# A change to a kernel

A Trainium2 kernel in raw Bass. Each change is traced through the code before it is run; then its result is given, and at the end why.

## The inputs

The reference program's inputs, by name, type and shape:

~~~text
L0_attn_x: float32 [16, 256, 128]
L0_attn_A_log: float32 [128, 16]
L0_attn_D_param: float32 [128]
L0_attn_W_bc: float32 [128, 32]
L0_attn_W_dt: float32 [128, 64]
L0_attn_W_dtproj: float32 [64, 128]
L0_attn_b_dtproj: float32 [128]
L0_ffn_gate_w: float32 [8, 128]
L0_ffn_w1: float32 [8, 128, 512]
L0_ffn_b1: float32 [8, 512]
L0_ffn_w2: float32 [8, 512, 128]
L0_ffn_b2: float32 [8, 128]
L1_attn_W_Q: float32 [128, 128]
L1_attn_W_K: float32 [128, 128]
L1_attn_W_V: float32 [128, 128]
L1_ffn_gamma: float32 [128]
L1_ffn_beta: float32 [128]
L1_ffn_Wg: float32 [8, 128]
L1_ffn_bg: float32 [8]
L1_ffn_W1: float32 [8, 512, 128]
L1_ffn_b1: float32 [8, 512]
L1_ffn_W2: float32 [8, 128, 512]
L1_ffn_b2: float32 [8, 128]
~~~

## The kernel

This version passes the check below. Parts that the changes do not touch are left out, as marked.

~~~python
from contextlib import ExitStack
import concourse.bass as bass
from concourse import mybir
ALU = mybir.AluOpType
ACT = mybir.ActivationFunctionType
AX_X = mybir.AxisListType.X
F32, F16, BF16 = mybir.dt.float32, mybir.dt.float16, mybir.dt.bfloat16
I32, U32 = mybir.dt.int32, mybir.dt.uint32
P = 128
SEQ, SLEN, D = 16, 256, 128
NTOK = SEQ * SLEN
TILES = NTOK // P
GROUPS = 8
TG = TILES // GROUPS
GC = TG * P
NS = 16
RANK = 64
NE = 8
HID = 512
HC = HID // P
HEADS, HD = 16, 8
LN_EPS = 1e-5
TOP_EPS = (1e-9, 1e-8)
BLOCKS = 72
TICKS = ((0, 7, 10, 11, 11, 11, 11, 11), (9,) * GROUPS)
LATE = 6
WINDOW = 4
CR = 4
PR = 4
SUMLAG = 3
FETCHED = 3
BPG = 9
QKV = 2
EXPS = 7
DRAIN = 7
BACK = 4
FR = 3
DOWN = 4
XIN = 4
XR = 8
RR = 4
AHEAD = 4
PAIRS = 2 * TILES
CHUNK = 8
CHUNKS = PAIRS // CHUNK
POOL_HIGH = (1, 4, 6)
assert BLOCKS >= 2 * TILES + NE - 1 and all(sum(t) == BLOCKS for t in TICKS) and BLOCKS % XR == 0 and XR % 2 == 0 and BLOCKS % RR == 0
CLOSE = sum(TICKS[0][:-1]) + NS
class Steps:
    def __init__(self, eng, sem):
        self.eng, self.sem, self.n = eng, sem, 0
    def done(self, ins):
        ins.then_inc(self.sem, 1)
        self.n += 1
    def wait(self):
        self.eng.wait_ge(self.sem, self.n)
    def seq(self, ins):
        self.done(ins)
        self.wait()
def build(nc, a, out):
    ctx = ExitStack()
    with ctx:
        def sb(name, shape, dt=F32):
            return ctx.enter_context(nc.sbuf_tensor(name, shape, dt))
        def ps(name, shape, dt=F32):
            return ctx.enter_context(nc.psum_tensor(name, shape, dt))
        def sem(name):
            return ctx.enter_context(nc.semaphore(name))
        def dram(name, shape, dt):
            return nc.dram_tensor(name, shape, dt, kind="Internal").ap()
        rows_dram = [dram(f"rows{l}", [NTOK, 2 * D], F16) for l in range(2)]
        NRES = 2 * NTOK
# ... lines 73 to 75 left out
        xT = sb("xT", [P, NTOK])
        big = sb("big", [P, NTOK])
# ... lines 78 to 86 left out
        b1_parts = sb("b1_parts", [P, P], F16)
        chosen = sb("chosen", [P, 2 * NE * HC], F16)
        rows = sb("rows", [P, 2, TG, 2 * D], F16)
# ... lines 90 to 93 left out
        b1 = sb("b1", [P, 2 * 2 * NE * HC])
        idf = sb("idf", [P, P])
# ... lines 96 to 98 left out
        ones = sb("ones", [P, P], BF16)
        pick = sb("pick", [96, 2 * NS], BF16)
        wbc = sb("wbc", [P, P])
        wdt = sb("wdt", [P, RANK])
        wdp = sb("wdp", [RANK, D])
        gate = sb("gate", [P, 2, NE])
        wqkv = sb("wqkv", [P, 3 * D])
        gb = sb("gb", [P, 2, D])
        cols = sb("cols", [P, 2 + NS])
        avec = sb("avec", [P, NS])
        bgate = sb("bgate", [P, NE])
        stats = sb("stats", [P, TILES, 6])
        mean = sb("mean", [P, TILES])
        vare = sb("vare", [P, TILES])
        rstd = sb("rstd", [P, TILES])
        ntmp = sb("ntmp", [P, TILES])
        logits = sb("logits", [P, TILES, NE])
# ... lines 116 to 119 left out
        topw = sb("topw", [P, 2, TILES])
# ... lines 121 to 123 left out
        pb = ps("pb", [P, 4, GC])
        ph = ps("ph", [P, 2, HID])
        px = ps("px", [P, 2 * GC], F16)
        po = ps("po", [P, GC])
# ... lines 128 to 130 left out
        s_b1T, s_b1h, s_b1p, s_b2p = sem("s_b1T"), sem("s_b1h"), sem("s_b1p"), sem("s_b2p")
# ... lines 132 to 139 left out
        s_back = [sem(f"s_back{i}") for i in range(BACK)]
        s_out = sem("s_out")
        s_pool = sem("s_pool")
        s_act = sem("s_act")
        s_dve = sem("s_dve")
        s_const = sem("s_const")
        s_aexp = sem("s_aexp")
        s_avec = sem("s_avec")
        s_whi, s_wlo = sem("s_whi"), sem("s_wlo")
        s_var, s_rstd = sem("s_var"), sem("s_rstd")
        s_xn = sem("s_xn")
        s_xnT = sem("s_xnT")
        s_xT = sem("s_xT")
        s_lg = sem("s_lg")
        s_bc, s_parts = sem("s_bc"), sem("s_parts")
        s_low, s_lowout = sem("s_low"), sem("s_lowout")
# ... lines 156 to 161 left out
        s_topw = sem("s_topw")
# ... lines 163 to 172 left out
        s_yT, s_yTT = sem("s_yT"), sem("s_yTT")
        s_att = sem("s_att")
        s_xr, s_xrout = sem("s_xr"), sem("s_xrout")
        s_l1, s_gelu = sem("s_l1"), sem("s_gelu")
        s_l2, s_res = sem("s_l2"), sem("s_res")
        s_x1 = sem("s_x1")
        s_add = sem("s_add")
        s_norm = sem("s_norm")
        s_xf, s_gb = sem("s_xf"), sem("s_gb")
        s_qkv, s_v = sem("s_qkv"), sem("s_v")
        s_qks, s_qke = sem("s_qks"), sem("s_qke")
        s_tran = sem("s_tran")
        block = ctx.enter_context(nc.Block())
# ... lines 186 to 190 left out
        var2, rstd2, tmp2 = (stats[:, :, :].rearrange("p t c -> p (t c)")[:, i * TILES:(i + 1) * TILES] for i in range(3))
# ... lines 192 to 197 left out
        tmp_a, tmp_b = (arena[:, 2 * HID + k * GC:2 * HID + (k + 1) * GC] for k in range(2))
# ... lines 199 to 202 left out
        x_all = x[:, :, :].rearrange("p t c -> p (t c)")
        xf = big[:, :].rearrange("p (t c) -> p t c", t=TILES)
        logits_all = logits[:, :, :].rearrange("p t k -> p (t k)")
        low = res[:, :, :].rearrange("p r c -> p (r c)")[0:RANK, 0:GC]
        product = decay_all.rearrange("p (k t c) -> p k t c", k=2, t=TG)
        py = pb[:, 3, :]
        c_stage = xrow[:, :, :].rearrange("p r c -> p (r c)").bitcast(F32).rearrange("p (k c) -> p k c", k=2)
        SMALL = 20
        def group(g):
            return bass.ds(g * GC, GC)
        def tile(g, t):
            return bass.ds(g * GC + t * P, P)
        def col(i):
            return bass.ds(i, 1)
        def ticks_of(l, g):
            return range(sum(TICKS[l][:g]), sum(TICKS[l][:g + 1]))
        def inverted_at(c):
            return 3 + 2 * c
        def po_of(l, b):
            return pb[:, 3, 0:D] if l == 1 and b % 2 else po[:, 0:D]
        def turned(par):
            return ph[:, 0, :] if par else py
        def xfT(par):
            return tmp_b if par else tmp_a
        def logs(g):
            return tmp_b if g % 2 else tmp_a
        def results(l, i):
            return big[:, i * GC:(i + 1) * GC] if l else decay[:, i, :]
        def highs(e, c):
            for i in range(CHUNK):
                q = c * CHUNK + i
                ins = e.tensor_scalar(high_one[:, c % 2, i, :], count_h[:, 0:BLOCKS], at_f[:, 1, q:q + 1],
                                      float(P * (q + 1)), ALU.is_equal, ALU.mult)
            return ins
        def block_at(tick, lag):
            b = tick - lag
            return b if 0 <= b < BLOCKS else None
        def c_row(at):
            return c_ring[:, at % CR - 2, :] if at % CR >= 2 else work[:, at % CR, :]
        def product_row(at):
            return work[:, 2 + at % PR, :]
        def tick_at(g, n):
            if g == GROUPS - 1:
                return CLOSE - NS + n
            first = LATE if g == 1 else 0
            here = ticks_of(0, g)
            for i, tick in enumerate(here):
                if n == first + (2 * i + 1) * (NS - first) // (2 * len(here)):
                    return tick
            return None
        def experts_of(e):
            values = {}
            def of(b):
                if b not in values:
                    values[b] = e.value_load(eid[0:1, col(b)], min_val=0, max_val=NE - 1)
                return values[b]
            return of
        @block.sync
        def _(e):
# ... lines 262 to 269 left out
                      (cols[:, 1:2], a["D_param"]), (cols[:, 2:2 + NS], a["A_log"]),
                                            (bgate[:, :], a["bg"].to_broadcast([P, NE]))]
            small += [(b1[:, (2 * k + l) * NE * HC:(2 * k + l + 1) * NE * HC], a[f"b1_{l}"])
                      for k in range(2) for l in range(2)]
            small += [(b2_raw[64 * k + l * NE:64 * k + (l + 1) * NE, :], a[f"b2_{l}"].rearrange("o (n d) -> (o n) d", n=NE))
                      for k in range(2) for l in range(2)]
            assert len(small) == SMALL
            for dst, src in small:
                e.dma_start(dst, src).then_inc(s_small, 16)
            def experts(i):
                l, n = i // NE, i % NE
                if i >= 8:
                    e.wait_ge(s_wlo, i - 7)
                e.dma_start(stage[:, i % 8, 0:HID], a[f"w1_{l}"][n]).then_inc(s_stage[i % 8], 16)
            for i in range(8):
                experts(i)
            def second(l):
                for n in range(0, NE, 2):
                    at = (l * NE + n) * HID
                    e.dma_start(w2f[:, at:at + 2 * HID].rearrange("p (n h) -> p n h", n=2),
                                a[f"w2_{l}"][n:n + 2].rearrange("n p h -> p n h")).then_inc(s_w2, 16)
            second(0)
            for dst, src in ((wqkv[:, :], a["wqkv"]), (gb[:, 0, :], a["gamma"].to_broadcast([P, D])),
                             (gb[:, 1, :], a["beta"].to_broadcast([P, D]))):
                e.dma_start(dst, src).then_inc(s_late, 16)
            for l in range(2):
                for g in range(GROUPS):
# ... lines 297 to 299 left out
                    if l == 0:
                        e.wait_ge(s_cT, g + 1)
                        e.dma_start(c_dram[:, group(g)], c_stage[112:128, g % 2, :]).then_inc(s_cst[g % 2], 16)
                        experts(8 + g)
                for k in range(2):
                    e.wait_ge(s_rout[k], 16 * (GROUPS // 2) * (l + 1))
                if l == 0:
                    second(1)
                    for k in range(2):
                        e.wait_ge(s_cst[k], 16 * GROUPS // 2)
                    e.wait_ge(s_topw, 1)
                    for g in range(GROUPS):
                        for n in range(NS):
# ... lines 313 to 360 left out
            def rows_low(l, g):
                e.wait_ge(s_rhi, l * GROUPS + g + 1)
                hi, lo = (rows[:, g % 2, :, k * D:(k + 1) * D] for k in range(2))
                e.tensor_tensor(lo, (xf if l else xn)[:, g * TG:(g + 1) * TG, :], hi, ALU.subtract).then_inc(s_rlo, 1)
# ... lines 365 to 385 left out
                def indices_in(l):
                    for k in range(2):
                        e.wait_ge(s_rout[k], 16 * (GROUPS // 2) * (l + 1))
                    e.wait_ge(s_idx, l + 1)
                def fetch(b):
                    at = l * BLOCKS + b
                    if at >= XR:
                        e.wait_ge(s_xr, (at - XR) // 2 + 1)
                    e.indirect_dma_start(xrow[:, b % XR, :], None, rows_dram[l],
                                         bass.IndirectOffsetOnAxis(row_of[:, b:b + 1], 0)).then_inc(s_row[b % XR], 16)
                def send(b):
                    e.wait_ge(s_res, l * BLOCKS + b + 1)
                    e.indirect_dma_start(res_dram[l], bass.IndirectOffsetOnAxis(pair_of[:, b:b + 1], 0),
                                         res[:, b % RR, :], None, bounds_check=NRES - 1,
                                         oob_is_err=False).then_inc(s_sent[b % RR], 16)
                def blocks_tick(tick):
                    if tick + AHEAD < BLOCKS:
                        fetch(tick + AHEAD)
                    if (b := block_at(tick, DOWN + 2)) is not None:
                        send(b)
                def weigh(at):
                    e.wait_ge(s_c[at % CR], 16 * (at // CR + 1))
                    e.wait_ge(s_scan, at + 1 + NS)
                    e.tensor_tensor(product_row(at), product_row(at), c_row(at), ALU.mult).then_inc(s_prod, 1)
# ... lines 410 to 423 left out
        @block.scalar
        def _(e):
            st = Steps(e, s_act)
            e.sem_inc(s_v, 1)
            e.wait_ge(s_small, 16 * SMALL)
            e.activation(avec[:, :], cols[:, 2:2 + NS], ACT.Exp).then_inc(s_aexp, 1)
            def rstd_of(n):
                e.wait_ge(s_var, n)
                st.seq(e.activation(ntmp[:, :], vare[:, :], ACT.Ln))
                e.activation(rstd[:, :], ntmp[:, :], ACT.Exp, scale=-0.5).then_inc(s_rstd, 1)
            def gate_exp(n):
                e.wait_ge(s_expin, n)
                e.activation(logits_all, logits_all, ACT.Exp).then_inc(s_expout, 1)
            rstd_of(1)
            def channels_out(g):
                e.wait_ge(s_xnT, g + 1)
                e.copy(xT[:, group(g)], py).then_inc(s_xT, 1)
            def low_out(g):
                e.wait_ge(s_low, g + 1)
                if g > 0:
                    e.wait_ge(s_pre, g)
                e.copy(low, pb[0:RANK, 2, :]).then_inc(s_lowout, 1)
            def c_out(g):
                e.wait_ge(s_bc, g + 1)
                if g >= 2:
                    e.wait_ge(s_cst[g % 2], 16 * (g // 2))
                e.copy(c_stage[96:128, g % 2, :], pb[96:128, 1, :]).then_inc(s_cT, 1)
            def softplus(g):
                e.wait_ge(s_pre, g + 1)
                if g >= 2:
                    e.wait_ge(s_delta, g)
                e.activation(logs(g), ph[:, 0, :], ACT.Abs, bias=cols[:, 0:1]).then_inc(s_abs, 1)
                if g % 2:
                    e.wait_ge(s_abs, g + 1)
                    for k in (g - 1, g):
                        st.done(e.activation(logs(k), logs(k), ACT.Exp, scale=-1.0))
                    st.wait()
                    for k in (g - 1, g):
                        e.activation(logs(k), logs(k), ACT.Ln, bias=1.0).then_inc(s_soft, 1)
            def weights_high(i):
                e.wait_ge(s_stage[i % 8], 32 if i >= NE else 16)
                sl = slice(i * HID, (i + 1) * HID)
                e.copy(w1h[:, sl], stage[:, i % 8, 0:HID]).then_inc(s_whi, 1)
            def rows_high(l, g):
                if l == 0:
                    e.wait_ge(s_xn, g + 1)
                else:
                    e.wait_ge(s_gb, g + 1)
                if g >= 2:
                    e.wait_ge(s_rout[g % 2], 16 * (g // 2 + l * GROUPS // 2))
                e.copy(rows[:, g % 2, :, 0:D], (xf if l else xn)[:, g * TG:(g + 1) * TG, :]).then_inc(s_rhi, 1)
# ... lines 475 to 487 left out
            def table_for(function):
                st.seq(e.activation(table[:, :], avec[0:1, 0:1], function))
            def decay_of(g, n):
                e.wait_ge(s_scan, g * NS + (n + 1))
                inner = [v.rearrange("p (s t) -> p s t", t=SLEN)[:, :, 1:SLEN] for v in (decay[:, n, :], big[:, group(g)])]
                e.activation(inner[0], inner[1], ACT.Exp, scale=avec[:, n:n + 1]).then_inc(s_a, 1)
            def block_in(l, b):
                pair = (l * BLOCKS + b) // 2
                e.wait_ge(s_xr, pair + 1)
                if pair >= 2:
                    e.wait_ge(s_l1, 2 * pair - 2)
                e.copy(xrT[:, pair % 2, :], px[:, 0:4 * D]).then_inc(s_xrout, 1)
            def block_gelu(l, b):
                at = l * BLOCKS + b
                e.wait_ge(s_l1, at + 1)
                if at >= FR:
                    e.wait_ge(s_l2, at - FR + 1)
                e.activation(hid_f[:, b % FR, :], ph[:, b % 2, :], ACT.Gelu).then_inc(s_gelu, 1)
            def block_out(l, b):
                at = l * BLOCKS + b
                e.wait_ge(s_l2, at + 1)
                e.wait_ge(s_sent[b % RR], 16 * (at // RR))
                e.copy(res[:, b % RR, :], po_of(l, b)).then_inc(s_res, 1)
            def blocks_tick(l, tick):
                if l == 1 and (b := block_at(tick, DOWN + 1)) is not None:
                    block_out(l, b)
                if (b := block_at(tick, 0)) is not None and b % 2 == 0:
                    block_in(l, b)
                if (b := block_at(tick, 2)) is not None:
                    block_gelu(l, b)
            def scan_group(g, due):
                for n in range(NS):
                    if (tick := tick_at(g, n)) is not None:
                        blocks_tick(0, tick)
                    if n % WINDOW == 0 and 0 < g * NS + n <= (GROUPS - 1) * NS:
                        due.extend(range(g * NS + n - WINDOW, g * NS + n))
                    if due and (tick is None or tick % 2 == 0):
                        for at in due:
                            decay_of(at // NS + 1, at % NS)
                        due.clear()
                        if g > 0:
                            table_for(ACT.Gelu)
                if g == GROUPS - 1:
                    for tick in range(CLOSE, BLOCKS + DRAIN):
                        blocks_tick(0, tick)
            e.wait_ge(s_wlo, 2 * NE)
            e.wait_ge(s_avec, 1)
            for n in range(NS):
                decay_of(0, n)
            due = []
            for g in range(GROUPS):
                scan_group(g, due)
            rstd_of(2)
            def normalise(g):
                for t in range(TG):
                    ins = e.activation(work_all[:, tile(g, t)], x_all[:, tile(g, t)], ACT.Identity,
                                       bias=ntmp[:, col(g * TG + t)], scale=rstd[:, col(g * TG + t)])
                ins.then_inc(s_xn, 1)
            e.wait_ge(s_norm, 1)
            normalise(0)
            normalise(1)
            e.wait_ge(s_var, 3)
            st.seq(e.activation(tmp2, var2, ACT.Ln))
            e.activation(rstd2, tmp2, ACT.Exp, scale=-0.5).then_inc(s_rstd, 1)
            for pair in range(0, GROUPS // 2 - 1):
                for par in range(2):
                    g = pair * 2 + par
                    e.wait_ge(s_xnT, g + (GROUPS + 1))
                    e.copy(xT[:, group(g)], turned(par)).then_inc(s_xT, 1)
                    normalise(g + 2)
            for g in range(GROUPS - 2, GROUPS):
                e.wait_ge(s_xnT, g + (GROUPS + 1))
                e.copy(xT[:, group(g)], turned(g % 2)).then_inc(s_xT, 1)
            for pair in range(0, GROUPS // 2):
                for par in range(2):
                    g = pair * 2 + par
                    rows_high(1, g)
                    e.wait_ge(s_xnT, g + (2 * GROUPS + 1))
                    e.wait_ge(s_lg, g + (GROUPS - 1))
                    e.copy(xfT(par), turned(par)).then_inc(s_xT, 1)
            gate_exp(2)
            def v_out(g):
                e.wait_ge(s_qkv, g + 2)
                if g >= 2:
                    e.wait_ge(s_tran, g)
                e.copy(v_of[g % 2].rearrange("p (t c h) -> p t c h", t=TG, c=HD),
                       pb[:, 2, :].rearrange("p (t h c) -> p t c h", t=TG, c=HD)).then_inc(s_v, 1)
            def head_exps(g):
                for k, at in enumerate((q_of[g % 2], work[:, 1, :])):
                    e.wait_ge(s_qks, g * 2 + (k + 2))
                    e.activation(at, at, ACT.Exp).then_inc(s_qke, 1)
            def head_group(g):
                for i, tick in enumerate(ticks_of(1, g)):
                    blocks_tick(1, tick)
                    if g + 1 < GROUPS:
                        if i == QKV + 1:
                            v_out(g + 1)
                        if i == EXPS:
                            head_exps(g + 1)
            e.wait_ge(s_topw, 2)
            v_out(0)
            head_exps(0)
            for g in range(GROUPS):
                head_group(g)
            for tick in range(BLOCKS, BLOCKS + DRAIN):
                blocks_tick(1, tick)
            for g in range(0, GROUPS):
                e.wait_ge(s_x1, g + (GROUPS + BACK + 1))
                e.dma_start(out[bass.ds(g * GC, GC), :].rearrange("(t p) d -> p t d", p=P),
                            x[:, bass.ds(g * TG, TG), :]).then_inc(s_out, 16)
            e.wait_ge(s_out, 16 * GROUPS)
        @block.tensor
        def _(e):
            e.sem_inc(s_qkv, 1)
            e.wait_ge(s_const, 1)
            e.wait_ge(s_small, 16 * SMALL)
            def to_channels(src, g, dst=py):
                for t in range(TG):
                    ins = e.transpose(dst[:, t * P:(t + 1) * P], src[:, tile(g, t)], idf[:, :])
                ins.then_inc(s_xnT, 1)
            def gate_logits(l, g, src):
                for t in range(TG):
                    at = (g * TG + t) * NE
                    ins = e.matmul(po[:, at:at + NE], src[:, tile(g, t)] if l == 0 else
                                   src[:, t * P:(t + 1) * P], gate[:, l, :], start=True, stop=True)
                ins.then_inc(s_lg, 1)
            def ranks(l):
                e.wait_ge(s_mask, l + 1)
                e.matmul(pb[:, 0, 0:TILES * NE], upper[:, :], mask[:, :], start=True, stop=True)
                e.matmul(pb[:, 1, 0:TILES * NE], ones[:, :], mask[:, :], start=True, stop=True).then_inc(s_rank, 1)
            e.transpose(pb[:, 0, 0:P], b1[:, :], idf[:, :]).then_inc(s_b1T, 1)
            e.wait_ge(s_xn, 1)
            to_channels(work_all, 0)
            for g in range(GROUPS):
                e.wait_ge(s_xT, g + 1)
                if g > 0:
                    e.wait_ge(s_lowout, g)
                e.matmul(pb[0:RANK, 2, :], wdt[:, :], xT[:, group(g)], start=True, stop=True).then_inc(s_low, 1)
                if g > 0:
                    e.wait_ge(s_parts, g)
                    e.wait_ge(s_cT, g)
                e.matmul(pb[:, 1, :], wbc[:, :], xT[:, group(g)], start=True, stop=True).then_inc(s_bc, 1)
                gate_logits(0, g, xT)
                if g + 1 < GROUPS:
# ... lines 632 to 634 left out
                if g > 0:
                    e.wait_ge(s_relu, g)
                e.matmul(ph[:, 0, :], wdp[:, :], low, start=True, stop=True).then_inc(s_pre, 1)
            ranks(0)
            e.wait_ge(s_slot, 1)
            def spread(g, n, bank, ready, c):
                e.matmul(pb[:, bank, :], pick[:, c + n:c + n + 1].to_broadcast([96, P]), parts[0:96, group(g)],
                         start=True, stop=True).then_inc(ready, 1)
            def b_row(g, n):
                at = g * NS + n
                if at >= 3:
                    e.wait_ge(s_scan, NS + at - 2)
                spread(g, n, at % 3, s_bb, 0)
            def y_sum(g, n):
                e.wait_ge(s_prod, g * NS + (n + 1))
                if n == 0:
                    e.wait_ge(s_att, g + 1)
                e.matmul(py, idf[:, :], product_row(g * NS + n), start=(n == 0), stop=(n == NS - 1))\
                    .then_inc(s_ysum, 1)
            def block_turn(l, b):
                at = l * BLOCKS + b
                for k in range(2):
                    e.wait_ge(s_row[(b + k) % XR], 16 * ((at + k) // XR + 1))
                if at >= 2:
                    e.wait_ge(s_xrout, at // 2)
                for k in range(4):
                    ins = e.transpose(px[:, k * D:(k + 1) * D], xrow[:, (b + k // 2) % XR, k % 2 * D:(k % 2 + 1) * D],
                                      idh[:, :])
                ins.then_inc(s_xr, 1)
# ... lines 664 to 693 left out
            def blocks_tick(l, tick, expert):
                if (b := block_at(tick, 0)) is not None and b % 2 == 0:
                    block_turn(l, b)
                if (b := block_at(tick, 2)) is not None:
                    block_up(l, b, expert)
                if (b := block_at(tick, DOWN)) is not None:
                    block_down(l, b, expert)
            def invert(l, c):
                e.wait_ge(s_low1, l * CHUNKS + c + 1)
                for i in range(CHUNK):
                    e.matmul(po[:, 0:BLOCKS], low_one[:, c % 2, i, :], high_one[:, c % 2, i, :],
                             start=(c == 0 and i == 0), stop=False)
                    ins = e.matmul(po[:, 0:BLOCKS], low_one[:, c % 2, i, :], high_row[:, c % 2, i, :],
                                   start=False, stop=(c == CHUNKS - 1 and i == CHUNK - 1))
                ins.then_inc(s_inv, 1)
            def to_tokens(g):
                e.wait_ge(s_yT, g + 1)
                for t in range(TG):
                    ins = e.transpose(py[:, t * P:(t + 1) * P], yT[:, t * P:(t + 1) * P], idf[:, :])
                ins.then_inc(s_yTT, 1)
            def scan_group(g, expert):
                for n in range(NS):
                    if n + 2 < NS:
                        b_row(g, n + 2)
                    elif g + 1 < GROUPS:
                        b_row(g + 1, n + 2 - NS)
                    for c in range(CHUNKS):
                        if inverted_at(c) == g * NS + n:
                            invert(0, c)
                    if n == LATE and g == 1:
                        e.wait_ge(s_b1p, 1)
                        e.wait_ge(s_b2p, 1)
                        e.wait_ge(s_w2, 8 * NE)
                    if n < SUMLAG and g > 0:
                        y_sum(g - 1, NS - SUMLAG + n)
                    if n == SUMLAG and g > 0:
                        to_tokens(g - 1)
                    if n == SUMLAG + 1:
                        y_sum(g, 0)
                    if n > SUMLAG:
                        y_sum(g, n - SUMLAG)
                    if (tick := tick_at(g, n)) is not None:
                        blocks_tick(0, tick, expert)
                if g == GROUPS - 1:
                    for n in range(NS - SUMLAG, NS):
                        y_sum(g, n)
                    for tick in range(CLOSE, BLOCKS + DRAIN):
                        blocks_tick(0, tick, expert)
                    to_tokens(g)
# ... lines 743 to 746 left out
                scan_group(g, expert)
            for g in range(GROUPS):
                e.wait_ge(s_xn, g + (GROUPS + 1))
                if g >= 2:
                    e.wait_ge(s_xT, g + (GROUPS - 1))
                to_channels(work_all, g, turned(g % 2))
            for g in range(GROUPS + 1):
                if g < GROUPS:
                    e.wait_ge(s_gb, g + 1)
                    e.wait_ge(s_xT, g + (2 * GROUPS - 1))
                    to_channels(big, g, turned(g % 2))
                if g > 0:
                    e.wait_ge(s_xT, g + 2 * GROUPS)
                    gate_logits(1, g - 1, xfT((g - 1) % 2))
            ranks(1)
            e.wait_ge(s_slot, 2)
            e.wait_ge(s_late, 48)
            def head_products(g):
                if g > 0:
                    e.wait_ge(s_qks, 2 * g + 1)
                    e.wait_ge(s_v, g + 1)
                for t in range(TG):
                    for k in range(3):
                        ins = e.matmul(pb[:, k, t * D:(t + 1) * D], xT[:, tile(g, t)], wqkv[:, k * D:(k + 1) * D],
                                       start=True, stop=True)
                ins.then_inc(s_qkv, 1)
            def head_group(g, expert):
                for i, tick in enumerate(ticks_of(1, g)):
                    blocks_tick(1, tick, expert)
                    if i == QKV and g + 1 < GROUPS:
                        head_products(g + 1)
# ... lines 778 to 788 left out
        def _(e):
# ... lines 790 to 792 left out
            for free in (s_delta, s_att, s_qks, s_tran):
                e.sem_inc(free, 1)
            def stats_of(src, g):
                for t in range(TG):
                    ins = e.bn_stats(stats[:, bass.ds(g * TG + t, 1), :].rearrange("p a c -> p (a c)"),
                                     src[:, tile(g, t)])
                return ins
            def moments(n):
# ... lines 801 to 803 left out
                st.seq(e.tensor_tensor(ntmp[:, :], ntmp[:, :], ntmp[:, :], ALU.mult))
                st.seq(e.tensor_tensor(vare[:, :], q_even, q_odd, ALU.add))
                e.tensor_scalar(mean[:, :], mean[:, :], 0.5, None, ALU.mult)
                st.seq(e.tensor_scalar(vare[:, :], vare[:, :], 1.0 / D, LN_EPS, ALU.mult, ALU.add))
                e.scalar_tensor_tensor(out=vare[:, :], in0=ntmp[:, :], scalar=0.25, in1=vare[:, :],
                                       op0=ALU.mult, op1=ALU.add).then_inc(s_var, 1)
                e.wait_ge(s_rstd, n)
                st.seq(e.tensor_tensor(ntmp[:, :], rstd[:, :], rstd[:, :], ALU.mult))
                st.seq(e.tensor_tensor(ntmp[:, :], ntmp[:, :], vare[:, :], ALU.mult))
                st.seq(e.tensor_scalar(ntmp[:, :], ntmp[:, :], -0.5, 1.5, ALU.mult, ALU.add))
                st.seq(e.tensor_tensor(rstd[:, :], rstd[:, :], ntmp[:, :], ALU.mult))
            def normalise(dst, src, g):
                for t in range(TG):
                    ins = e.tensor_scalar(dst[:, tile(g, t)], src[:, tile(g, t)],
                                          mean[:, col(g * TG + t)],
                                          rstd[:, col(g * TG + t)], ALU.subtract, ALU.mult)
                return ins
            def lows(l, c):
# ... lines 822 to 827 left out
                if l == 0 or c in POOL_HIGH:
                    e.wait_ge(s_high1, POOL_HIGH.index(c) + CHUNKS + 1 if l else c + 1)
                else:
                    st.seq(highs(e, c))
# ... lines 832 to 834 left out
            def rows_at(l):
                e.wait_ge(s_inv, (l + 1) * CHUNKS)
                v = po[:, 0:BLOCKS]
                st.seq(e.tensor_scalar(empty, v, 0.0, float(NRES + P), ALU.is_equal, ALU.mult))
                st.seq(e.scalar_tensor_tensor(out=pair_of[:, :], in0=v, scalar=float(-P), in1=empty,
                                              op0=ALU.add, op1=ALU.add))
                e.tensor_scalar(row_of[:, :], pair_of[:, :], NTOK - 1, None, ALU.bitwise_and).then_inc(s_idx, 1)
            def route(l):
                full, scratch = [P, TILES, NE], [0]
                def place(n):
                    scratch[0] += n
                    return work_all[:, scratch[0] - n:scratch[0]]
                def tk(v):
                    return v.rearrange("p (t k) -> p t k", t=TILES)
# ... lines 849 to 897 left out
                st.seq(e.tensor_reduce(hit[0:1, :], hits3, AX_X, ALU.add))
                e.tensor_scalar(eid[:, :], hit[0:1, :], float(NE - 1), None, ALU.min).then_inc(s_slot, 1)
                for c in range(CHUNKS if l else 0):
                    lows(l, c)
# ... lines 902 to 907 left out
                st.seq(e.tensor_scalar(sums, sums, 1.0, None, ALU.add))
                st.seq(e.reciprocal(topw[:, 0, :], sums))
                e.tensor_tensor(topw[:, 1, :], topw[:, 0, :], second_e, ALU.mult).then_inc(s_topw, 1)
                e.wait_ge(s_topw, l + 1)
            def combine(l, turn_, q):
                g = turn_ * BACK + q
                e.wait_ge(s_back[q], turn_ * 32 + (32 + l * (32 * GROUPS // BACK)))
                for k in range(2):
                    for t in range(TG):
                        at = x_all[:, tile(g, t)]
                        ins = e.scalar_tensor_tensor(out=at, in0=results(l, 2 * q + k)[:, t * D:(t + 1) * D],
                                                     scalar=topw[:, k, col(g * TG + t)], in1=at,
                                                     op0=ALU.mult, op1=ALU.add)
                    if k == 0:
                        st.seq(ins)
                ins.then_inc(s_x1, 1)
                e.wait_ge(s_x1, g + (BACK + 1 + l * GROUPS))
            for i in range(XIN):
                e.wait_ge(s_x[i], 16)
# ... lines 927 to 934 left out
            e.wait_ge(s_aexp, 1)
            e.tensor_scalar(avec[:, :], avec[:, :], -1.0, None, ALU.mult).then_inc(s_avec, 1)
            def scan_input(g):
                e.wait_ge(s_bc, g + 1)
                pg, left = parts[0:96, group(g)], hid[0:96, 0, :]
                st.seq(e.tensor_copy(pg, pb[0:96, 1, :]))
                e.tensor_tensor(left, pb[0:96, 1, :], pg, ALU.subtract).then_inc(s_parts, 1)
                e.wait_ge(s_parts, g + 1)
                e.tensor_copy(parts[32:64, group(g)], hid[32:64, 0, :])
                st.seq(e.tensor_copy(parts[64:96, group(g)], hid[64:96, 0, :]))
                st.seq(e.tensor_tensor(hid[64:96, 0, :], hid[64:96, 0, :], parts[64:96, group(g)], ALU.subtract))
                st.seq(e.tensor_copy(parts[64:96, group(g)], hid[64:96, 0, :]))
            def above_zero(g):
                e.wait_ge(s_abs, g + 1)
                e.tensor_scalar(big[:, group(g)], ph[:, 0, :], cols[:, 0:1], 0.0, ALU.add, ALU.max).then_inc(s_relu, 1)
            def soft(g, log):
                e.wait_ge(s_soft, g + 1)
                e.wait_ge(s_relu, g + 1)
                e.tensor_tensor(big[:, group(g)], big[:, group(g)], log, ALU.add).then_inc(s_delta, 1)
                st.seq(e.engine_nop())
            AHEAD = 2
            for g in range(AHEAD):
                normalise(work_all, x_all, g).then_inc(s_xn, 1)
            e.wait_ge(s_b1h, 1)
            e.tensor_tensor(b1_parts[64:128, :], pb[64:128, 0, 0:P], b1_parts[64:128, :], ALU.subtract).then_inc(s_b1p, 1)
            scan_input(0)
            above_zero(0)
            for pair in range(0, GROUPS // 2 - 1):
                g = pair * 2
                normalise(work_all, x_all, g + 2).then_inc(s_xn, 1)
                scan_input(g + 1)
                above_zero(g + 1)
                normalise(work_all, x_all, g + 3).then_inc(s_xn, 1)
                scan_input(g + 2)
                for k in range(2):
# ... lines 970 to 975 left out
            e.wait_ge(s_rlo, GROUPS)
            e.wait_ge(s_lg, GROUPS)
            st.seq(e.tensor_copy(logits_all, po[:, 0:TILES * NE]))
            route(0)
            def block_out(l, b):
                at = l * BLOCKS + b
                e.wait_ge(s_l2, at + 1)
                if at >= RR:
                    e.wait_ge(s_sent[b % RR], 16 * (at // RR))
                e.tensor_copy(res[:, b % RR, :], po[:, 0:D]).then_inc(s_res, 1)
            def blocks_tick(l, tick):
                if (b := block_at(tick, DOWN + 1)) is not None:
                    block_out(l, b)
            dx = work[:, 6, :]
            def drive(g, n):
                at = g * NS + n
                e.wait_ge(s_bb, at + 1)
                e.tensor_tensor(pb[:, at % 3, :], dx, pb[:, at % 3, :], ALU.mult).then_inc(s_bx, 1)
            def scan(g, n):
                at = g * NS + n
                e.wait_ge(s_a, at + 1)
                e.wait_ge(s_bx, at + 1)
                if at >= PR:
                    e.wait_ge(s_ysum, at - PR + 1)
                e.tensor_tensor_scan(product_row(at), decay[:, n, :], pb[:, at % 3, :],
                                     0.0, ALU.mult, ALU.add).then_inc(s_scan, 1)
            def weigh(g, n):
                at = g * NS + n
                e.wait_ge(s_c[at % CR], 16 * (at // CR + 1))
                e.wait_ge(s_scan, g * NS + (n + 1 + NS))
                e.tensor_tensor(product_row(at), product_row(at), c_row(at), ALU.mult).then_inc(s_prod, 1)
            def begin_scan(g):
                st.seq(e.tensor_tensor(dx, big[:, group(g)], xT[:, group(g)], ALU.mult))
                drive(g, 0)
            def skip_in(g):
                e.wait_ge(s_ysum, (g + 1) * NS)
                e.scalar_tensor_tensor(out=yT, in0=xT[:, group(g)], scalar=cols[:, 1:2], in1=py,
                                       op0=ALU.mult, op1=ALU.add).then_inc(s_yT, 1)
            def end_scan(g):
                e.wait_ge(s_yTT, g + 1)
                e.tensor_tensor(x_all[:, group(g)], x_all[:, group(g)], py, ALU.add).then_inc(s_att, 1)
            def scan_group(g):
                for n in range(NS):
                    if n + 1 < NS:
                        drive(g, n + 1)
                    if (tick := tick_at(g, n)) is not None:
                        blocks_tick(0, tick)
                    scan(g, n)
                    for c in range(CHUNKS):
                        if inverted_at(c) == g * NS + n + 1:
                            lows(0, c)
                    if inverted_at(CHUNKS) == g * NS + n + 1:
                        rows_at(0)
                    if n >= 1 and g == 0:
                        weigh(g, n - 1)
                    if n == SUMLAG - 1 and g > 0:
                        skip_in(g - 1)
                    if n == SUMLAG and g > 0:
                        end_scan(g - 1)
                if g == 0:
                    weigh(g, NS - 1)
                if g + 1 < GROUPS:
                    begin_scan(g + 1)
                if g == GROUPS - 1:
                    skip_in(g)
                    for tick in range(CLOSE, BLOCKS + DRAIN):
                        blocks_tick(0, tick)
                    end_scan(g)
# ... lines 1044 to 1052 left out
            moments(2)
            e.scalar_tensor_tensor(out=ntmp[:, :], in0=mean[:, :], scalar=-1.0, in1=rstd[:, :],
                                   op0=ALU.mult, op1=ALU.mult).then_inc(s_norm, 1)
            st.seq(e.tensor_tensor(tmp2, rstd[:, :], rstd[:, :], ALU.mult))
            st.seq(e.scalar_tensor_tensor(out=tmp2, in0=vare[:, :], scalar=-LN_EPS, in1=tmp2,
                                          op0=ALU.add, op1=ALU.mult))
            e.tensor_scalar(var2, tmp2, LN_EPS, None, ALU.add).then_inc(s_var, 1)
            e.wait_ge(s_rstd, 3)
            st.seq(e.tensor_tensor(tmp2, rstd2, rstd2, ALU.mult))
            st.seq(e.tensor_tensor(tmp2, tmp2, var2, ALU.mult))
            st.seq(e.tensor_scalar(tmp2, tmp2, -0.5, 1.5, ALU.mult, ALU.add))
            st.seq(e.tensor_tensor(rstd2, rstd2, tmp2, ALU.mult))
            e.wait_ge(s_late, 48)
            def scaled(g):
                e.wait_ge(s_xn, g + (GROUPS + 1))
                for t in range(TG):
                    at, i = tile(g, t), g * TG + t
                    ins = e.scalar_tensor_tensor(out=big[:, at], in0=work_all[:, at], scalar=rstd2[:, i:i + 1],
                                                 in1=gb[:, 0, :], op0=ALU.mult, op1=ALU.mult)
                ins.then_inc(s_xf, 1)
            def shifted(g):
                e.wait_ge(s_xf, g + 1)
                v = big[:, group(g)].rearrange("p (t c) -> p t c", t=TG)
                e.tensor_tensor(v, v, gb[:, 1, :].unsqueeze(1).to_broadcast([P, TG, D]), ALU.add).then_inc(s_gb, 1)
            for g in range(GROUPS):
                scaled(g)
                if g > 0:
                    shifted(g - 1)
            shifted(GROUPS - 1)
            e.wait_ge(s_lg, 2 * GROUPS)
            st.seq(e.tensor_tensor(logits[:, :, :], po[:, 0:TILES * NE].rearrange("p (t k) -> p t k", t=TILES),
                                   bgate[:, :].unsqueeze(1).to_broadcast([P, TILES, NE]), ALU.add))
            e.wait_ge(s_add, GROUPS)
            route(1)
            rows_at(1)
            k_, t_, o_ = (work[:, i, :] for i in (1, 3, 4))
            raw = t_[:, TG * HD * HD:2 * TG * HD * HD]
            qmax, kmax, qsum, ksum = (work[:, 5, i * 64:i * 64 + n] for i, n in enumerate((64, 32, 64, 32)))
            full = [P, HEADS, HD, HD]
            last = [P, HD, HD, HEADS]
            def head_shift(g):
                psq = pb[:, 0, :].rearrange("p (c d) -> p c d", d=HD)
                psk = pb[:, 1, :].rearrange("p (t h d) -> p t d h", t=TG, d=HD)
                e.wait_ge(s_qkv, g + 2)
                e.tensor_reduce(qmax, psq, AX_X, ALU.max)
                st.seq(e.tensor_reduce(kmax.rearrange("p (t d) -> p t d", t=TG), psk, AX_X, ALU.max))
                e.tensor_tensor(q_of[g % 2].rearrange("p (c d) -> p c d", d=HD), psq,
                                qmax.unsqueeze(2).to_broadcast([P, TG * HEADS, HD]), ALU.subtract).then_inc(s_qks, 1)
                e.tensor_tensor(k_.rearrange("p (t d h) -> p t d h", t=TG, d=HD), psk,
                                kmax.rearrange("p (t d) -> p t d", t=TG).unsqueeze(3).to_broadcast(
                                    [P, TG, HD, HEADS]), ALU.subtract).then_inc(s_qks, 1)
            def head_state(g):
                e.wait_ge(s_qke, g * 2 + 2)
# ... lines 1106 to 1147 left out
def kernel(**inputs):
# ... lines 1149 to 1153 left out
    def columns(b):
        return b.reshape(NE, HC, P).transpose(2, 0, 1).reshape(P, NE * HC)
# ... lines 1156 to 1170 left out
    aps = {k: nc.dram_tensor("in_" + k, w.shape, mybir.dt.from_np(w.dtype), kind="ExternalInput").ap()
           for k, w in arrays.items()}
    out = nc.dram_tensor("out", [NTOK, D], F32, kind="ExternalOutput").ap()
# ... lines 1174 to 1177 left out
~~~

## The check

Each version is built for the chip and then run in the instruction-level simulator with its race detector on. The run must end, and the outputs must be finite and agree with the reference within bounds. A version can fail by a data race, a semaphore race, a deadlock, NaN or inf, wrong values, a read of memory that it has not written, or a refusal by the build. The simulator fills memory that was never written with NaN and refuses most reads of bytes that still belong to an earlier tile.

## Change 1, to the kernel above

~~~diff
--- before.py
+++ after.py
@@ -102,6 +102,8 @@
         wdt = sb("wdt", [P, RANK])
         wdp = sb("wdp", [RANK, D])
         gate = sb("gate", [P, 2, NE])
+        gate1 = sb("gate1", [P, NE])
+        gbc = sb("gbc", [P, 2])
         wqkv = sb("wqkv", [P, 3 * D])
         gb = sb("gb", [P, 2, D])
         cols = sb("cols", [P, 2 + NS])
@@ -146,7 +148,7 @@
         s_aexp = sem("s_aexp")
         s_avec = sem("s_avec")
         s_whi, s_wlo = sem("s_whi"), sem("s_wlo")
-        s_var, s_rstd = sem("s_var"), sem("s_rstd")
+        s_var = sem("s_var")
         s_xn = sem("s_xn")
         s_xnT = sem("s_xnT")
         s_xT = sem("s_xT")
@@ -176,6 +178,7 @@
         s_l1, s_gelu = sem("s_l1"), sem("s_gelu")
         s_l2, s_res = sem("s_l2"), sem("s_res")
         s_x1 = sem("s_x1")
+        s_scl = sem("s_scl")
         s_add = sem("s_add")
         s_norm = sem("s_norm")
         s_xf, s_gb = sem("s_xf"), sem("s_gb")
@@ -207,7 +210,7 @@
         product = decay_all.rearrange("p (k t c) -> p k t c", k=2, t=TG)
         py = pb[:, 3, :]
         c_stage = xrow[:, :, :].rearrange("p r c -> p (r c)").bitcast(F32).rearrange("p (k c) -> p k c", k=2)
-        SMALL = 20
+        SMALL = 22
         def group(g):
             return bass.ds(g * GC, GC)
         def tile(g, t):
@@ -222,8 +225,6 @@
             return pb[:, 3, 0:D] if l == 1 and b % 2 else po[:, 0:D]
         def turned(par):
             return ph[:, 0, :] if par else py
-        def xfT(par):
-            return tmp_b if par else tmp_a
         def logs(g):
             return tmp_b if g % 2 else tmp_a
         def results(l, i):
@@ -273,6 +274,7 @@
                       for k in range(2) for l in range(2)]
             small += [(b2_raw[64 * k + l * NE:64 * k + (l + 1) * NE, :], a[f"b2_{l}"].rearrange("o (n d) -> (o n) d", n=NE))
                       for k in range(2) for l in range(2)]
+            small += [(gbc[:, 0:1], a["gamma"].rearrange("o d -> d o")), (gbc[:, 1:2], a["beta"].rearrange("o d -> d o"))]
             assert len(small) == SMALL
             for dst, src in small:
                 e.dma_start(dst, src).then_inc(s_small, 16)
@@ -427,14 +429,18 @@
             e.sem_inc(s_v, 1)
             e.wait_ge(s_small, 16 * SMALL)
             e.activation(avec[:, :], cols[:, 2:2 + NS], ACT.Exp).then_inc(s_aexp, 1)
-            def rstd_of(n):
-                e.wait_ge(s_var, n)
-                st.seq(e.activation(ntmp[:, :], vare[:, :], ACT.Ln))
-                e.activation(rstd[:, :], ntmp[:, :], ACT.Exp, scale=-0.5).then_inc(s_rstd, 1)
+            def weight(l, g):
+                q = g % BACK
+                e.wait_ge(s_topw, l + 1)
+                e.wait_ge(s_back[q], g // BACK * 32 + (32 + l * (32 * GROUPS // BACK)))
+                for k in range(2):
+                    for t in range(TG):
+                        at = results(l, 2 * q + k)[:, t * D:(t + 1) * D]
+                        ins = e.activation(at, at, ACT.Identity, scale=topw[:, k, col(g * TG + t)])
+                    ins.then_inc(s_scl, 1)
             def gate_exp(n):
                 e.wait_ge(s_expin, n)
                 e.activation(logits_all, logits_all, ACT.Exp).then_inc(s_expout, 1)
-            rstd_of(1)
             def channels_out(g):
                 e.wait_ge(s_xnT, g + 1)
                 e.copy(xT[:, group(g)], py).then_inc(s_xT, 1)
@@ -537,7 +543,8 @@
             due = []
             for g in range(GROUPS):
                 scan_group(g, due)
-            rstd_of(2)
+            for g in range(GROUPS):
+                weight(0, g)
             def normalise(g):
                 for t in range(TG):
                     ins = e.activation(work_all[:, tile(g, t)], x_all[:, tile(g, t)], ACT.Identity,
@@ -546,9 +553,6 @@
             e.wait_ge(s_norm, 1)
             normalise(0)
             normalise(1)
-            e.wait_ge(s_var, 3)
-            st.seq(e.activation(tmp2, var2, ACT.Ln))
-            e.activation(rstd2, tmp2, ACT.Exp, scale=-0.5).then_inc(s_rstd, 1)
             for pair in range(0, GROUPS // 2 - 1):
                 for par in range(2):
                     g = pair * 2 + par
@@ -558,13 +562,8 @@
             for g in range(GROUPS - 2, GROUPS):
                 e.wait_ge(s_xnT, g + (GROUPS + 1))
                 e.copy(xT[:, group(g)], turned(g % 2)).then_inc(s_xT, 1)
-            for pair in range(0, GROUPS // 2):
-                for par in range(2):
-                    g = pair * 2 + par
-                    rows_high(1, g)
-                    e.wait_ge(s_xnT, g + (2 * GROUPS + 1))
-                    e.wait_ge(s_lg, g + (GROUPS - 1))
-                    e.copy(xfT(par), turned(par)).then_inc(s_xT, 1)
+            for g in range(GROUPS):
+                rows_high(1, g)
             gate_exp(2)
             def v_out(g):
                 e.wait_ge(s_qkv, g + 2)
@@ -591,10 +590,13 @@
                 head_group(g)
             for tick in range(BLOCKS, BLOCKS + DRAIN):
                 blocks_tick(1, tick)
-            for g in range(0, GROUPS):
-                e.wait_ge(s_x1, g + (GROUPS + BACK + 1))
-                e.dma_start(out[bass.ds(g * GC, GC), :].rearrange("(t p) d -> p t d", p=P),
-                            x[:, bass.ds(g * TG, TG), :]).then_inc(s_out, 16)
+            for g in range(GROUPS + 2):
+                if g < GROUPS:
+                    weight(1, g)
+                if g >= 2:
+                    e.wait_ge(s_x1, g - 2 + (GROUPS + BACK + 1))
+                    e.dma_start(out[bass.ds((g - 2) * GC, GC), :].rearrange("(t p) d -> p t d", p=P),
+                                x[:, bass.ds((g - 2) * TG, TG), :]).then_inc(s_out, 16)
             e.wait_ge(s_out, 16 * GROUPS)
         @block.tensor
         def _(e):
@@ -608,14 +610,16 @@
             def gate_logits(l, g, src):
                 for t in range(TG):
                     at = (g * TG + t) * NE
-                    ins = e.matmul(po[:, at:at + NE], src[:, tile(g, t)] if l == 0 else
-                                   src[:, t * P:(t + 1) * P], gate[:, l, :], start=True, stop=True)
+                    ins = e.matmul(po[:, at:at + NE], src[:, tile(g, t)], gate1[:, :] if l else gate[:, 0, :],
+                                   start=True, stop=True)
                 ins.then_inc(s_lg, 1)
             def ranks(l):
                 e.wait_ge(s_mask, l + 1)
                 e.matmul(pb[:, 0, 0:TILES * NE], upper[:, :], mask[:, :], start=True, stop=True)
                 e.matmul(pb[:, 1, 0:TILES * NE], ones[:, :], mask[:, :], start=True, stop=True).then_inc(s_rank, 1)
-            e.transpose(pb[:, 0, 0:P], b1[:, :], idf[:, :]).then_inc(s_b1T, 1)
+            e.transpose(pb[:, 0, 0:P], b1[:, :], idf[:, :])
+            e.matmul(pb[:, 0, P:P + NE], gbc[:, 1:2].to_broadcast([P, P]), gate[:, 1, :], start=True, stop=True)\
+                .then_inc(s_b1T, 1)
             e.wait_ge(s_xn, 1)
             to_channels(work_all, 0)
             for g in range(GROUPS):
@@ -750,14 +754,11 @@
                 if g >= 2:
                     e.wait_ge(s_xT, g + (GROUPS - 1))
                 to_channels(work_all, g, turned(g % 2))
-            for g in range(GROUPS + 1):
-                if g < GROUPS:
-                    e.wait_ge(s_gb, g + 1)
-                    e.wait_ge(s_xT, g + (2 * GROUPS - 1))
-                    to_channels(big, g, turned(g % 2))
                 if g > 0:
-                    e.wait_ge(s_xT, g + 2 * GROUPS)
-                    gate_logits(1, g - 1, xfT((g - 1) % 2))
+                    e.wait_ge(s_xT, g + GROUPS)
+                    gate_logits(1, g - 1, xT)
+            e.wait_ge(s_xT, 2 * GROUPS)
+            gate_logits(1, GROUPS - 1, xT)
             ranks(1)
             e.wait_ge(s_slot, 2)
             e.wait_ge(s_late, 48)
@@ -807,7 +808,8 @@
                 st.seq(e.tensor_scalar(vare[:, :], vare[:, :], 1.0 / D, LN_EPS, ALU.mult, ALU.add))
                 e.scalar_tensor_tensor(out=vare[:, :], in0=ntmp[:, :], scalar=0.25, in1=vare[:, :],
                                        op0=ALU.mult, op1=ALU.add).then_inc(s_var, 1)
-                e.wait_ge(s_rstd, n)
+                e.wait_ge(s_var, n)
+                st.seq(e.tensor_scalar(rstd[:, :], vare[:, :], -0.5, None, ALU.mult))
                 st.seq(e.tensor_tensor(ntmp[:, :], rstd[:, :], rstd[:, :], ALU.mult))
                 st.seq(e.tensor_tensor(ntmp[:, :], ntmp[:, :], vare[:, :], ALU.mult))
                 st.seq(e.tensor_scalar(ntmp[:, :], ntmp[:, :], -0.5, 1.5, ALU.mult, ALU.add))
@@ -911,13 +913,9 @@
                 e.wait_ge(s_topw, l + 1)
             def combine(l, turn_, q):
                 g = turn_ * BACK + q
-                e.wait_ge(s_back[q], turn_ * 32 + (32 + l * (32 * GROUPS // BACK)))
                 for k in range(2):
-                    for t in range(TG):
-                        at = x_all[:, tile(g, t)]
-                        ins = e.scalar_tensor_tensor(out=at, in0=results(l, 2 * q + k)[:, t * D:(t + 1) * D],
-                                                     scalar=topw[:, k, col(g * TG + t)], in1=at,
-                                                     op0=ALU.mult, op1=ALU.add)
+                    e.wait_ge(s_scl, (l * GROUPS + g) * 2 + k + 1)
+                    ins = e.tensor_tensor(x_all[:, group(g)], x_all[:, group(g)], results(l, 2 * q + k), ALU.add)
                     if k == 0:
                         st.seq(ins)
                 ins.then_inc(s_x1, 1)
@@ -956,7 +954,9 @@
             for g in range(AHEAD):
                 normalise(work_all, x_all, g).then_inc(s_xn, 1)
             e.wait_ge(s_b1h, 1)
-            e.tensor_tensor(b1_parts[64:128, :], pb[64:128, 0, 0:P], b1_parts[64:128, :], ALU.subtract).then_inc(s_b1p, 1)
+            e.tensor_tensor(b1_parts[64:128, :], pb[64:128, 0, 0:P], b1_parts[64:128, :], ALU.subtract)
+            e.tensor_tensor(bgate[:, :], bgate[:, :], pb[:, 0, P:P + NE], ALU.add)
+            e.tensor_scalar(gate1[:, :], gate[:, 1, :], gbc[:, 0:1], None, ALU.mult).then_inc(s_b1p, 1)
             scan_input(0)
             above_zero(0)
             for pair in range(0, GROUPS // 2 - 1):
@@ -1056,8 +1056,8 @@
             st.seq(e.tensor_tensor(tmp2, rstd[:, :], rstd[:, :], ALU.mult))
             st.seq(e.scalar_tensor_tensor(out=tmp2, in0=vare[:, :], scalar=-LN_EPS, in1=tmp2,
                                           op0=ALU.add, op1=ALU.mult))
-            e.tensor_scalar(var2, tmp2, LN_EPS, None, ALU.add).then_inc(s_var, 1)
-            e.wait_ge(s_rstd, 3)
+            st.seq(e.tensor_scalar(var2, tmp2, LN_EPS, None, ALU.add))
+            st.seq(e.tensor_scalar(rstd2, var2, -0.5, None, ALU.mult))
             st.seq(e.tensor_tensor(tmp2, rstd2, rstd2, ALU.mult))
             st.seq(e.tensor_tensor(tmp2, tmp2, var2, ALU.mult))
             st.seq(e.tensor_scalar(tmp2, tmp2, -0.5, 1.5, ALU.mult, ALU.add))
@@ -1081,6 +1081,8 @@
             shifted(GROUPS - 1)
             e.wait_ge(s_lg, 2 * GROUPS)
             st.seq(e.tensor_tensor(logits[:, :, :], po[:, 0:TILES * NE].rearrange("p (t k) -> p t k", t=TILES),
+                                   rstd2.unsqueeze(2).to_broadcast([P, TILES, NE]), ALU.mult))
+            st.seq(e.tensor_tensor(logits[:, :, :], logits[:, :, :],
                                    bgate[:, :].unsqueeze(1).to_broadcast([P, TILES, NE]), ALU.add))
             e.wait_ge(s_add, GROUPS)
             route(1)
~~~

### Trace

1. The diff, in order:
 - New SBUF tensors `gate1` [128,8] and `gbc` [128,2]. `s_rstd` goes and `s_scl` comes. `SMALL` becomes 22, `xfT` goes, and two small DMAs load `gbc` from gamma and beta.
 - Scalar: `rstd_of` goes. `weight(l, g)` scales `results` in place by `topw`, with two `s_scl` increments per group. The second-norm Ln/Exp pair goes, and so do the `xfT` copies with their `s_xnT`, `s_lg` and `s_xT` traffic. `weight(1, g)` is interleaved with the output DMAs.
 - Tensor: an extra matmul into `pb[:, 0, P:P+NE]`. Layer 1 gate logits read `xT` and `gate1`.
 - Vector: `moments` and the `rstd2` seed become a multiply. `combine` uses plain adds. `bgate` and `gate1` are prepared at the start. Logits are multiplied by `rstd2`.

2. Small loads. The list held 20 entries by its assert, and two more make 22. The printed waits use `16 * SMALL` = 352. `gbc[:, 0:1]` is [128,1] and its source, `[1, D]` rearranged, is [D,1]. The growth is 32 + 8 bytes per partition, and one semaphore is swapped for one.

3. Start of the tensor queue. The transpose writes bank 0 columns 0..127, then the matmul writes columns 128..135 with `start=True`. Does the second destroy the first? The Trainium skill's PSUM page says that the first flag clears bits over the bank, not data, and nothing accumulates onto the transpose. Matmuls complete in program order, so `s_b1T` on the second covers both. The stationary operand is `gbc[:, 1:2]` broadcast to 128 columns, the form that `spread` also gives. Every output partition gets beta · gate[:,1,:], which is the shape needed beside `bgate`.

4. Vector reads of bank 0 follow `wait_ge(s_b1h, 1)`; the line raising it is left out. The next printed bank 0 write is `ranks(0)`, behind `s_mask`, which Vector's own `route(0)` leads to. `gate1` carries `s_b1p`. The tensor engine waits `s_b1p` at group 1, n = LATE, long before it reads `gate1`. `bgate` is next read in the layer 1 logits, after many Vector waits. `tensor_scalar` with the [P,1] pointer `gbc[:, 0:1]` is a legal form.

5. `weight` and `combine`. For l=0, g=0 the `s_back[0]` wait is 32, for g=4 it is 64, and for l=1 they are 96 and 128. These equal the removed formula `turn_*32 + 32 + l*64`. Increments of `s_scl`: g=0 gives 1 and 2, g=7 gives 15 and 16, layer 1 g=0 gives 17 and 18, and the last is 32. `combine` waits `(l*8+g)*2+k+1`: 1, 2, ..., 16, then 17 to 32. They match. Is `topw` stable? `weight(0, ·)` ends before layer 0's last combine can finish, and `route(1)` rewrites `topw` after that.

6. Could the gathers and `weight(0, 4)` deadlock? The second-round gather into slot 0 needs the first combine, which needs only `s_scl` 1 and 2, already raised by `weight(0, 0)`. The gather's own wait lines are left out. In layer 1 the Scalar loop does `weight(1, g)` up to g=2 before the first `s_x1` wait. Group 4's gather needs only combine 0, so the chain closes.

7. Channel path of layer 1. For g=1 the tensor engine transposes, then waits `s_xT` ≥ 9, which the copy of group 0 gives (8 from layer 0 plus 1). For g=7 it waits 15, then finally 16, and Scalar makes exactly 16 copies. `s_lg` goes to 16 = `2 * GROUPS`. Writes to `po` follow `s_xn` ≥ 9, hence `s_norm`, which Vector raises after its layer 0 `block_out` reads. The removed `xfT` copies take their own waits with them, and `rows_high(1, g)` keeps `s_gb` and `s_rout`. Whether a left-out line still waits on `s_xT` above 16 is not visible.

8. Algebra of the folded gate. The second norm scales a zero-mean row by `rstd2`, then gamma and beta. So logits = rstd2 · (xn · (gamma·gate)) + beta·gate + bg. The Vector lines multiply `po` by `rstd2.unsqueeze(2)`, then add `bgate`. This is right if `rstd2` is right.

9. Is `rstd` right? The removed code was Ln, then Exp with scale -0.5, giving v^(-1/2). It was refined by y(1.5 - 0.5·v·y²). The new seed is `e.tensor_scalar(rstd[:, :], vare[:, :], -0.5, None, ALU.mult)`, which is -0.5·v. The exponent has become a factor. For v = 1 the seed is -0.5. Then `ntmp` = 0.25, times v 0.25, then 0.25·(-0.5)+1.5 = 1.375, and `rstd` = -0.6875. The correct value is 1. For v = 2 the seed is -1, the factor is 0.5 and the result is -0.5 against 0.707. For v near 0 the result is near 0 instead of a large value.

10. Does any later line repair this? One Newton step cannot, because with a negative seed it heads for the negative root. `normalise` multiplies by `rstd` directly, so layer 0's xn is flipped and scaled by about 0.69. That xn feeds `wdt`, `wbc`, the gate and the rows. B, C, the softplus and the scan are nonlinear together, so the sign does not cancel. Top experts are chosen from negated logits.

11. The second norm repeats it: `st.seq(e.tensor_scalar(rstd2, var2, -0.5, None, ALU.mult))`, with the same Newton lines. The removed `s_rstd` waits leave no stray waiter in the printed lines. `moments(n)` waits `s_var` ≥ n after its own increment, with n = 1 and 2, and the third increment and its waiter are both gone.

12. Could it be NaN or inf instead? The polynomial has no division or root, so moderate v stays finite. With v = 3 the first stage gives about 2.8, so var2 is near 24 and `rstd2` near 2·10^4. Values of `xf` might then pass the F16 range in `rows`. That needs residual rows of variance well above 1, which the printed lines do not establish. At v near 1, var2 is near 0.47 and everything stays small.

13. Weighing. Orders, counts and operands of the weighting and gate hunks close. The seed -0.5·v in both norms is a fault on every schedule and reaches all outputs. The forecast is finite wrong values. An overflow through F16 rows is the lesser possibility, and a race in left-out lines comes after that.

Verdict before the run: it gives wrong values (chance of passing: 3 in 100).

### Result

The version produced NaN or inf.

~~~text
NonfiniteError: rows has 128 nonfinite elements, 0.1953125%
~~~

## Trying a fix

Step 9 found this fault, and step 11 its copy on `rstd2`: -0.5 became a factor. The message's 128 nonfinite `rows` elements equal one token's `D`; 0.1953125% makes 65536, one `P` x `TG` x `D` half. Step 12's overflow likely supplies them. Both seeds need -0.5 as exponent.

~~~diff
--- before.py
+++ after.py
@@ -810,5 +810,5 @@
                                        op0=ALU.mult, op1=ALU.add).then_inc(s_var, 1)
                 e.wait_ge(s_var, n)
-                st.seq(e.tensor_scalar(rstd[:, :], vare[:, :], -0.5, None, ALU.mult))
+                st.seq(e.tensor_scalar(rstd[:, :], vare[:, :], -0.5, None, ALU.pow))
                 st.seq(e.tensor_tensor(ntmp[:, :], rstd[:, :], rstd[:, :], ALU.mult))
                 st.seq(e.tensor_tensor(ntmp[:, :], ntmp[:, :], vare[:, :], ALU.mult))
@@ -1058,5 +1058,5 @@
                                           op0=ALU.add, op1=ALU.mult))
             st.seq(e.tensor_scalar(var2, tmp2, LN_EPS, None, ALU.add))
-            st.seq(e.tensor_scalar(rstd2, var2, -0.5, None, ALU.mult))
+            st.seq(e.tensor_scalar(rstd2, var2, -0.5, None, ALU.pow))
             st.seq(e.tensor_tensor(tmp2, rstd2, rstd2, ALU.mult))
             st.seq(e.tensor_tensor(tmp2, tmp2, var2, ALU.mult))
~~~

Each seed becomes the inverse square root of a variance kept positive by `LN_EPS`, so the retained Newton step refines the right root and the large `rows` values go. Both operations stay on Vector behind the same waits; counts and space are unchanged. The risks are the build's acceptance of the power operation and a second fault in the gate or weighting hunks, whose printed counts close. A pass is likely. Chance of passing: 87 in 100.

The patched version was refused by the build.

~~~text
DOES NOT COMPILE: (TensorScalarPtr: I-18822)Source Kernel "kernel:"File "kernel.py",line 812 [INTERNAL_ERROR] [NCC_IXCG864] ISA check failed
 6# 0x00005578B58E859B in bin/walrus_driver
[cut]
~~~

### A second try, on top of the first

The run shows that the diagnosis was not reached by a value check: the patch fell short at the build. The refusal, cut after its stack, names `TensorScalarPtr`, line 812 and a failed ISA check. Counting from the hunk at 808, line 812 is the patched `rstd` seed; its operand form is otherwise that of accepted lines, so `ALU.pow` there is the likely objection. The change's -0.5 factor still has to become an inverse square root. A repair must supply a positive seed, here with operations Vector has. Reading the fp32 bits as an integer, halving and negating them and adding 1597463007 gives one: for v = 1 the bits 1065353216 become 1064786399, or 0.966. Three Newton steps then finish it. Restoring Ln and Exp would also do, but would undo the removal of `s_rstd`.

~~~diff
--- before.py
+++ after.py
@@ -810,9 +810,10 @@
                                        op0=ALU.mult, op1=ALU.add).then_inc(s_var, 1)
                 e.wait_ge(s_var, n)
-                st.seq(e.tensor_scalar(rstd[:, :], vare[:, :], -0.5, None, ALU.pow))
-                st.seq(e.tensor_tensor(ntmp[:, :], rstd[:, :], rstd[:, :], ALU.mult))
-                st.seq(e.tensor_tensor(ntmp[:, :], ntmp[:, :], vare[:, :], ALU.mult))
-                st.seq(e.tensor_scalar(ntmp[:, :], ntmp[:, :], -0.5, 1.5, ALU.mult, ALU.add))
-                st.seq(e.tensor_tensor(rstd[:, :], rstd[:, :], ntmp[:, :], ALU.mult))
+                st.seq(e.tensor_scalar(rstd[:, :].bitcast(I32), vare[:, :].bitcast(I32), -0.5, 1597463007.0, ALU.mult, ALU.add))
+                for _ in range(3):
+                    st.seq(e.tensor_tensor(ntmp[:, :], rstd[:, :], rstd[:, :], ALU.mult))
+                    st.seq(e.tensor_tensor(ntmp[:, :], ntmp[:, :], vare[:, :], ALU.mult))
+                    st.seq(e.tensor_scalar(ntmp[:, :], ntmp[:, :], -0.5, 1.5, ALU.mult, ALU.add))
+                    st.seq(e.tensor_tensor(rstd[:, :], rstd[:, :], ntmp[:, :], ALU.mult))
             def normalise(dst, src, g):
                 for t in range(TG):
@@ -1058,9 +1059,10 @@
                                           op0=ALU.add, op1=ALU.mult))
             st.seq(e.tensor_scalar(var2, tmp2, LN_EPS, None, ALU.add))
-            st.seq(e.tensor_scalar(rstd2, var2, -0.5, None, ALU.pow))
-            st.seq(e.tensor_tensor(tmp2, rstd2, rstd2, ALU.mult))
-            st.seq(e.tensor_tensor(tmp2, tmp2, var2, ALU.mult))
-            st.seq(e.tensor_scalar(tmp2, tmp2, -0.5, 1.5, ALU.mult, ALU.add))
-            st.seq(e.tensor_tensor(rstd2, rstd2, tmp2, ALU.mult))
+            st.seq(e.tensor_scalar(rstd2.bitcast(I32), var2.bitcast(I32), -0.5, 1597463007.0, ALU.mult, ALU.add))
+            for _ in range(3):
+                st.seq(e.tensor_tensor(tmp2, rstd2, rstd2, ALU.mult))
+                st.seq(e.tensor_tensor(tmp2, tmp2, var2, ALU.mult))
+                st.seq(e.tensor_scalar(tmp2, tmp2, -0.5, 1.5, ALU.mult, ALU.add))
+                st.seq(e.tensor_tensor(rstd2, rstd2, tmp2, ALU.mult))
             e.wait_ge(s_late, 48)
             def scaled(g):
~~~

The seed lies within about 3.5 percent of the root, and three steps bring it to fp32 rounding. Rounding the integer in fp32 disturbs only low bits that Newton removes. Every step waits on `s_act`'s Vector counterpart through `st.seq`, so order and space stay as they were. The new risk is how the integer views with float constants are built and converted; a fault hidden in the gate or weighting hunks comes next. A pass is more likely than not. Chance of passing: 82 in 100.

The patched version passed the check.

The pass confirms that a positive seed within a few percent of the inverse square root, refined by three Newton steps, ends the nonfinite `rows` when it is used for both `rstd` and `rstd2`; the patched version was not run on a chip. It cures the fault and leaves `rstd` and `rstd2` computed on Vector without `s_rstd`. It gives up the single refinement: each seed now takes three, which adds eight waited Vector operations after it. No run tested either seed alone or the new seed with one step, and the likely layer and token stay unshown.

## Why change 1 failed

The deciding rule comes from the code: a single Newton step for v^(-1/2) gives the root only from a seed near it. With -0.5v the refined value is 0.0625v⁴ - 0.75v, growing as v⁴/16. The second norm repeats this on `var2`, about v·rstd², so `rstd2` grows roughly as v³⁶. Before the change, Ln followed by Exp with `scale=-0.5` protected both norms. A chip would at the least give wrong values.

The trace in hindsight. Steps 9 and 11 found the faulty seed in both norms, but step 13 picked the wrong consequence. Step 12 reached the right path, "`rstd2` near 2·10^4" and the F16 range of `rows`, then set it aside because large variance was not established. The opposite, that every token stays near v = 1, was not established either, and the forecast rested on it.

Step 10 is false in general: "with a negative seed it heads for the negative root". The factor 1.5 - 0.125v³ changes sign at v³ = 12, v about 2.29. Beyond that the result is positive and diverges, as the trace's own v = 3 gives +2.8. "Flipped and scaled by about 0.69" holds only near v = 1.

The closed form, a fourth power applied twice, was derivable from the printed lines. By the second norm `x` has gained the scan output and the layer 0 expert results, over 4096 tokens, so a single outlier row is enough. The input data are not printed, so this made non-finite values more probable, not certain.

To carry over. When a change replaces the seed of a Newton reciprocal square root, expand seed plus step as a polynomial in v and evaluate it for the largest plausible row, through every later norm and into any F16 buffer, before choosing between wrong values and non-finite ones.
